# A change to a kernel

A Trainium2 kernel in raw Bass. Each change is traced through the code before it is run; then its result is given, and at the end why.

## The inputs

The reference program's inputs, by name, type and shape:

~~~text
L0_attn_x: float32 [2, 4096, 256]
L0_attn_sin: float32 [1024, 16]
L0_attn_cos: float32 [1024, 16]
L0_attn_decay: float32 [16, 2, 1]
L0_attn_Wq: float32 [256, 256]
L0_attn_Wv: float32 [256, 256]
L0_attn_Wo: float32 [256, 256]
L0_attn_Wg: float32 [256, 256]
L0_attn_ln_g: float32 [256]
L0_attn_ln_b: float32 [256]
L0_ffn_gate_W: float32 [256, 8]
L0_ffn_W1: float32 [8, 256, 512]
L0_ffn_b1: float32 [8, 512]
L0_ffn_W2: float32 [8, 512, 256]
L0_ffn_b2: float32 [8, 256]
~~~

## The kernel

This version passes the check below. Parts that the changes do not touch are left out, as marked.

~~~python
from contextlib import ExitStack
import concourse.bass as bass
from concourse import mybir
F32 = mybir.dt.float32
F16 = mybir.dt.float16
U32 = mybir.dt.uint32
I32 = mybir.dt.int32
ALU = mybir.AluOpType
ACT = mybir.ActivationFunctionType
AX_X = mybir.AxisListType.X
P = 128
D = 256
DC = D // P
E = 8
HID = 512
HC = HID // P
TOKENS = 8192
BLK = 512
NB = TOKENS // BLK
BLOCKS_PER_SEQ = 8
S = BLK // P
TILE = 256
TS = TILE // P
REGION = TOKENS + TILE
TILES = (2 * TOKENS + E * (TILE - 1)) // TILE
ROW = 528
ROWF = ROW // 2
META = 2 * D // 2
NO_TOKEN = 20000.0
WSCALE = 64.0
LN_EPS = 1e-05
W_Q, W_V, W_G, W_O = range(4)
def wait(eng, sem, value, beside=None):
    if not isinstance(value, int) or value > 0:
        if beside is not None and not isinstance(value, int):
            eng.wait_ge(*beside)
        eng.wait_ge(sem, value)
def build_attend(nc, io, keep):
    x1, wf16, m8, count_acc = keep["x1"], keep["wf16"], keep["m8"], keep["count_acc"]
    region = io["region"]
    with ExitStack() as ctx:
        def sb(name, shape, dt):
            return ctx.enter_context(nc.sbuf_tensor(name, shape, dt))
        def sem(name):
            return ctx.enter_context(nc.semaphore(name))
# ... lines 46 to 57 left out
        gate_w = sb("gate_w", [P, DC, E], F32)
        wa_hi = sb("wa_hi", [P, 4, DC, D], F16)
        wa_lo = sb("wa_lo", [P, 4, DC, D], F16)
        xT32 = [sb(f"xT32_{u}", [P, DC * BLK], F32) for u in range(2)]
        xT_hi = sb("xT_hi", [P, DC, BLK], F16)
# ... lines 63 to 65 left out
        y = sb("y", [P, DC, BLK], F32)
        gate = [sb(f"gate_{u}", [P, DC * BLK], F32) for u in range(2)]
        wa32 = gate[1][:, :].rearrange("p (w d) -> p w d", w=4)
        yn = sb("yn", [P, DC * BLK], F32)
        z_hi = sb("z_hi", [P, DC, BLK], F16)
        z_lo = sb("z_lo", [P, DC, BLK], F16)
        row = [sb(f"row_{u}", [P, S, ROWF], F32) for u in range(2)]
        x1_new = [sb(f"x1_new_{u}", [P, S * D], F32) for u in range(2)]
        x1T = sb("x1T", [P, DC * BLK], F32)
        wf32 = sb("wf32", [P, DC * HID], F32)
        bn_y = sb("bn_y", [P, S, 6], F32)
        mv_y = sb("mv_y", [P, S, 2], F32)
        rs_y = sb("rs_y", [P, 3, S], F32)
        bn_x = sb("bn_x", [P, S, 6], F32)
        mv_x = sb("mv_x", [P, S, 2], F32)
        rs_x = sb("rs_x", [P, 3, S], F32)
        logits = sb("logits", [P, S, E], F32)
        m8_new = sb("m8_new", [P, S, E], F32)
        i8 = sb("i8", [P, S, E], U32)
        chosen = sb("chosen", [P, 2, S], F32)
        onehot = sb("onehot", [P, 2, S, E], F32)
        mask = sb("mask", [P, S, E], F16)
        block_sum = sb("block_sum", [P, E], F32)
        position = sb("position", [P, S, E], F32)
        picked = sb("picked", [P, 2, S, E], F32)
        slot = [sb(f"slot_{u}", [P, 2, S], U32) for u in range(2)]
        token = sb("token", [P, S], F32)
        ps_a = ctx.enter_context(nc.psum_tensor("ps_a", [P, 3 * BLK], F32))
        ps_b = ctx.enter_context(nc.psum_tensor("ps_b", [P, 3 * BLK], F32))
        ps_t = ctx.enter_context(nc.psum_tensor("ps_t", [P, 2 * BLK], F32))
        vqg = [ps_a, ps_b]
        yT = ps_a[:, 0:2 * BLK]
        ps_logits = ps_a[:, 2 * BLK:2 * BLK + S * E]
        ps_pos = ps_a[:, 2 * BLK + 64:2 * BLK + 64 + S * E]
        par_in = sem("par_in")
# ... lines 101 to 105 left out
        scattered = [sem("scattered_0"), sem("scattered_1")]
        set_done = sem("set_done")
        wa_hi_done = sem("wa_hi_done")
        wa_lo_done = sem("wa_lo_done")
# ... lines 110 to 113 left out
        scanned = sem("scanned")
        gated = sem("gated")
        y_done = sem("y_done")
        carried = sem("carried")
# ... lines 118 to 127 left out
        yn_by_channel = sem("yn_by_channel")
        affine = sem("affine")
        z_done = sem("z_done")
        zhi_done = sem("zhi_done")
        zlo_done = sem("zlo_done")
        out_projected = sem("out_projected")
        residual = sem("residual")
        x1_done = sem("x1_done")
        row_hi = sem("row_hi")
        row_lo = sem("row_lo")
        x1_by_channel = sem("x1_by_channel")
        x1T_done = sem("x1T_done")
        routed = sem("routed")
        logits_read = sem("logits_read")
        top_done = sem("top_done")
        top_kept = sem("top_kept")
        index_done = sem("index_done")
        chosen_done = sem("chosen_done")
        onehot_done = sem("onehot_done")
        mask_done = sem("mask_done")
        summed = sem("summed")
        counted = sem("counted")
        pos_done = sem("pos_done")
        pos_read = sem("pos_read")
        picked_done = sem("picked_done")
        slots_done = sem("slots_done")
        meta_done = sem("meta_done")
        token_next = sem("token_next")
        wf_scaled = sem("wf_scaled")
        wf_hi_done = sem("wf_hi_done")
        wf_lo_done = sem("wf_lo_done")
        N_PAR = 9
        def pipeline(eng, step):
            for i in range(4):
                step(i // 2, i % 2, True, i >= 1, i >= 2, i >= 3)
            with eng.Fori(2, NB // 2 - 1) as j:
                for u in range(2):
                    step(j, u, True, True, True, True)
            for u in range(2):
                step(NB // 2 - 1, u, True, True, True, True)
            step(NB // 2, 0, False, True, True, True)
            step(NB // 2, 1, False, False, True, True)
            step(NB // 2 + 1, 0, False, False, False, True)
        block = ctx.enter_context(nc.Block())
        @block.sync
        def _(sp):
# ... lines 174 to 179 left out
            def keep_x1(b, u):
                sp.dma_start(x1[:, bass.ds(b * S * D, S * D)], x1_new[u][:, :]).then_inc(x1_kept[u], 16)
            def load(j, u):
                i = 2 * j + u
                wait(sp, x_hi, i - 1)
                wait(sp, x_lo, i - 1)
                sp.dma_start(xT32[u][:, :], io["xT"][i]).then_inc(xT_in[u], 16)
                if isinstance(i, int) and i < 2:
                    wait(sp, wa_lo_done, i)
                    sp.dma_start(wa32[:, :, :], io["wa"][i]).then_inc(wa_in[u], 16)
                if not (isinstance(i, int) and i == 0):
                    load_tokens(i - 1, 1 - u)
            def load_tokens(b, u):
                wait(sp, x1_done, b - 1)
                sp.dma_start(x_tok[u][:, :].rearrange("p (s d) -> p s d", s=S),
                             io["x_tok"][b]).then_inc(xtok_in[u], 16)
                if not (isinstance(b, int) and b < 2):
                    keep_x1(b - 2, u)
            for i in range(4):
# ... lines 199 to 209 left out
        def _(pe):
            pe.wait_ge(par_in, 16 * N_PAR)
            pe.wait_ge(wa_lo_done, 2)
            pe.wait_ge(set_done, 1)
            def project(c, parts=(0, 1, 2)):
                for n in parts:
                    w = (W_V, W_Q, W_G)[n]
                    dst = vqg[c][:, n * BLK:(n + 1) * BLK]
                    m = 0
                    for k in range(DC):
                        for a, b in ((wa_hi, xT_hi), (wa_lo, xT_hi), (wa_hi, xT_lo)):
                            last = nc.tensor.matmul(dst, a[:, w, k, c * P:(c + 1) * P], b[:, k, :],
                                                    start=(m == 0), stop=(m == 3 * DC - 1))
                            m += 1
                if 2 in parts:
                    last.then_inc(projected, 1)
            def enter(i):
                wait(pe, x_hi, i + 1)
                wait(pe, x_lo, i + 1)
                wait(pe, y_done, 2 * i - 1)
                project(1, (0,))
            enter(0)
            project(1, (1,))
            def step(j, u, now, prev, prev2, prev3):
                i = 2 * j + u
                more = now and not (isinstance(i, int) and i == NB - 1)
                if now:
                    project(1, (2,))
                if prev3:
                    wait(pe, mask_done, i - 2)
                    wait(pe, counted, i - 3)
                    for s in range(S):
                        dst = ps_pos[:, s * E:(s + 1) * E]
# ... lines 243 to 246 left out
                    last.then_inc(pos_done, 1)
                if prev:
                    wait(pe, y_normed, i)
                    wait(pe, residual, i - 1)
                    for c in range(DC):
                        for s in range(S):
                            last = nc.tensor.transpose(
                                ps_t[:, c * BLK + s * P:c * BLK + (s + 1) * P],
                                yn[:, s * D + c * P:s * D + (c + 1) * P], ident[:, :])
                    last.then_inc(yn_by_channel, 1)
                if now:
                    if prev3:
                        wait(pe, pos_read, i - 2)
                    project(0)
                if prev:
                    wait(pe, zlo_done, i)
                    for s in range(S):
                        m = 0
                        for c in range(DC):
                            for a, b in ((z_hi, wa_hi), (z_lo, wa_hi), (z_hi, wa_lo)):
                                last = nc.tensor.matmul(ps_t[:, s * D:(s + 1) * D], a[:, c, s * P:(s + 1) * P],
                                                        b[:, W_O, c, :], start=(m == 0), stop=(m == 3 * DC - 1))
                                m += 1
                    last.then_inc(out_projected, 1)
                if now:
                    wait(pe, y_done, 2 * i + 2)
                    for s in range(S):
                        for c in range(DC):
                            last = nc.tensor.transpose(yT[:, s * D + c * P:s * D + (c + 1) * P],
                                                       y[:, c, s * P:(s + 1) * P], ident[:, :])
                    last.then_inc(y_by_token, 1)
                if more:
                    enter(i + 1)
                if prev2:
                    wait(pe, x1_done, i - 1)
                    if prev:
                        wait(pe, residual, i)
                    for c in range(DC):
                        for s in range(S):
                            last = nc.tensor.transpose(
                                ps_t[:, c * BLK + s * P:c * BLK + (s + 1) * P],
                                x1_new[u][:, s * D + c * P:s * D + (c + 1) * P], ident[:, :])
                    last.then_inc(x1_by_channel, 1)
                if more:
                    project(1, (1,))
                if prev2:
                    wait(pe, x1T_done, i - 1)
                    if not now:
                        wait(pe, pos_read, i - 2)
                    for s in range(S):
                        for c in range(DC):
                            last = nc.tensor.matmul(ps_logits[:, s * E:(s + 1) * E],
                                                    x1T[:, c * BLK + s * P:c * BLK + (s + 1) * P],
                                                    gate_w[:, c, :], start=(c == 0), stop=(c == DC - 1))
                    last.then_inc(routed, 1)
            pipeline(pe, step)
        @block.vector
        def _(dve):
# ... lines 305 to 311 left out
            for u in range(2):
                last = v.memset(row[u][:, :, :], 0.0)
            last.then_inc(set_done, 1)
            dve.wait_ge(par_in, 16 * N_PAR)
            dve.wait_ge(set_done, 1)
            v.tensor_scalar(ln_gb[:, :, :], ln_gb[:, :, :], 0.5 / WSCALE, None, ALU.mult).then_inc(set_done, 1)
            for h in range(2):
                dve.wait_ge(wa_hi_done, h + 1)
                v.scalar_tensor_tensor(out=wa_lo[:, :, h, :], in0=wa32[:, :, :], scalar=WSCALE,
                                       in1=wa_hi[:, :, h, :], op0=ALU.mult,
                                       op1=ALU.subtract).then_inc(wa_lo_done, 1)
            def retain(i, u, c):
                n = 1 - c
                wait(dve, projected, 2 * i + n + 1)
                wait(dve, carried, 2 * i + n - 1)
                if n == 0:
                    wait(dve, y_by_token, i)
                v.tensor_tensor_scan(y[:, c, :], lam[:, c:c + 1].broadcast_to([P, BLK]),
                                     vqg[c][:, 0:BLK], carry[:, c:c + 1], ALU.mult,
                                     ALU.add).then_inc(scanned, 1)
                wait(dve, tanh_done, 2 * i + n + 1)
                g = gate[u][:, c * BLK:(c + 1) * BLK]
                v.scalar_tensor_tensor(out=g, in0=g, scalar=1.0, in1=vqg[c][:, 2 * BLK:3 * BLK],
                                       op0=ALU.add, op1=ALU.mult).then_inc(gated, 1)
                wait(dve, scanned, 2 * i + n + 1)
                v.tensor_scalar(carry[:, c:c + 1], y[:, c, BLK - 1:BLK], keep_state[:, bass.ds(i + 1, 1)], None,
                                ALU.mult).then_inc(carried, 1)
                wait(dve, carried, 2 * i + n + 1)
                v.scalar_tensor_tensor(out=y[:, c, :], in0=vqg[c][:, BLK:2 * BLK],
                                       scalar=1.0 / (WSCALE * WSCALE), in1=y[:, c, :],
                                       op0=ALU.mult, op1=ALU.mult).then_inc(y_done, 1)
            def step(j, u, now, prev, prev2, prev3):
                i = 2 * j + u
                b = i - 2
                if prev3:
                    wait(dve, pos_done, b)
                    v.tensor_tensor(position[:, :, :], ps_pos.rearrange("p (s e) -> p s e", s=S),
                                    region_base[:, :].unsqueeze(1).broadcast_to([P, S, E]),
                                    ALU.add).then_inc(pos_read, 1)
                if now:
                    retain(i, u, 1)
                if prev3:
                    wait(dve, summed, b)
                    v.tensor_tensor(count_acc[:, :], count_acc[:, :], block_sum[:, :], ALU.add).then_inc(counted, 1)
                    wait(dve, pos_read, b)
                    v.tensor_tensor(picked[:, :, :, :], onehot[:, :, :, :],
                                    position[:, :, :].unsqueeze(1).broadcast_to([P, 2, S, E]),
                                    ALU.mult).then_inc(picked_done, 1)
                    wait(dve, picked_done, b)
                    with nc.allow_low_precision("row numbers are whole and below 2^24"):
                        v.tensor_reduce(slot[1 - u][:, :, :], picked[:, :, :, :], AX_X, ALU.add).then_inc(slots_done, 1)
                if prev:
                    wait(dve, affine, 2 * i)
                    wait(dve, gated, 2 * i)
                    v.tensor_tensor(yn[:, :], yn[:, :], gate[1 - u][:, :], ALU.mult).then_inc(z_done, 1)
                if prev:
                    wait(dve, zhi_done, i)
                    wait(dve, out_projected, i - 1)
                    v.tensor_tensor(z_lo[:, :, :], yn[:, :].rearrange("p (c t) -> p c t", c=DC),
                                    z_hi[:, :, :], ALU.subtract).then_inc(zlo_done, 1)
                if now:
                    retain(i, u, 0)
                if prev:
                    wait(dve, out_projected, i)
                    wait(dve, xtok_in[1 - u], 16 * (j + u))
                    t = x_tok[1 - u]
                    v.scalar_tensor_tensor(out=t[:, :], in0=ps_t[:, :], scalar=1.0 / WSCALE, in1=t[:, :],
                                           op0=ALU.mult, op1=ALU.add).then_inc(residual, 1)
                if now:
                    wait(dve, rstd_y, i)
                    wait(dve, y_by_token, i + 1)
                    for s in range(S):
                        last = v.bn_stats(bn_y[:, s, :], yT[:, s * D:(s + 1) * D])
                    last.then_inc(bn_y_done, 1)
                    wait(dve, bn_y_done, i + 1, beside=(set_done, 1))
                    for s in range(S):
                        last = v.bn_aggr(mv_y[:, s, :], bn_y[:, s, :])
                    last.then_inc(stats_y, 1)
                if prev:
                    wait(dve, rstd_x, i - 1)
                    wait(dve, residual, i)
                    for s in range(S):
                        last = v.bn_stats(bn_x[:, s, :], t[:, s * D:(s + 1) * D])
                    last.then_inc(bn_x_done, 1)
                    wait(dve, bn_x_done, i, beside=(set_done, 1))
                    for s in range(S):
                        last = v.bn_aggr(mv_x[:, s, :], bn_x[:, s, :])
                    last.then_inc(stats_x, 1)
                if prev2:
                    wait(dve, row_hi, i - 1)
                    rowh = row[u][:, :, :].bitcast(F16)
                    v.tensor_tensor(rowh[:, :, D:2 * D],
                                    x1_new[u][:, :].rearrange("p (s d) -> p s d", s=S),
                                    rowh[:, :, 0:D], ALU.subtract).then_inc(row_lo, 1)
                if prev2:
                    wait(dve, routed, b + 1)
                    wait(dve, top_kept, b)
                    v.tensor_copy(logits[:, :, :], ps_logits.rearrange("p (s e) -> p s e", s=S)
                                  ).then_inc(logits_read, 1)
                    wait(dve, logits_read, b + 1, beside=(set_done, 1))
                    for s in range(S):
                        last = v.max(m8_new[:, s, :], logits[:, s, :])
                    last.then_inc(top_done, 1)
                    wait(dve, top_done, b + 1, beside=(set_done, 1))
                    for s in range(S):
                        last = v.max_index(i8[:, s, :], m8_new[:, s, :], logits[:, s, :])
                    last.then_inc(index_done, 1)
                    wait(dve, index_done, b + 1)
                    wait(dve, meta_done, b)
                    v.tensor_copy(chosen[:, :, :], i8[:, :, 0:2].rearrange("p s k -> p k s")
                                  ).then_inc(chosen_done, 1)
                    wait(dve, chosen_done, b + 1)
                    v.tensor_tensor(onehot[:, :, :, :],
                                    iota_e[:, :].unsqueeze(1).unsqueeze(1).broadcast_to([P, 2, S, E]),
                                    chosen[:, :, :].unsqueeze(3).broadcast_to([P, 2, S, E]),
                                    ALU.is_equal).then_inc(onehot_done, 1)
                    wait(dve, onehot_done, b + 1)
                    v.tensor_tensor(mask[:, :, :], onehot[:, 0, :, :], onehot[:, 1, :, :],
                                    ALU.add).then_inc(mask_done, 1)
                    wait(dve, mask_done, b + 1)
                    v.tensor_reduce(block_sum[:, :], mask[:, :, :].rearrange("p s e -> p e s"), AX_X,
                                    ALU.add).then_inc(summed, 1)
            pipeline(dve, step)
        @block.scalar
        def _(act):
            a = nc.scalar
            for h in range(2):
                act.wait_ge(wa_in[h], 16)
                a.activation(wa_hi[:, :, h, :], wa32[:, :, :], ACT.Copy, scale=WSCALE).then_inc(wa_hi_done, 1)
            def split_x(b, u, loads):
                wait(act, xT_in[u], 16 * loads)
                wait(act, projected, 2 * b)
                a.activation(xT_hi[:, :, :], xT32[u][:, :].rearrange("p (c t) -> p c t", c=DC),
                             ACT.Copy).then_inc(x_hi, 1)
            split_x(0, 0, 1)
            def step(j, u, now, prev, prev2, prev3):
                i = 2 * j + u
                if now:
                    wait(act, projected, 2 * i + 1)
                    wait(act, z_done, i - 1)
                    a.activation(gate[u][:, BLK:2 * BLK], ps_b[:, 2 * BLK:3 * BLK], ACT.Tanh,
                                 scale=0.5 / WSCALE).then_inc(tanh_done, 1)
                if prev:
                    wait(act, yn_by_channel, i)
                    wait(act, set_done, 2)
                    for c in range(DC):
                        a.activation(yn[:, c * BLK:(c + 1) * BLK], ps_t[:, c * BLK:(c + 1) * BLK], ACT.Identity,
                                     scale=ln_gb[:, 0, c:c + 1], bias=ln_gb[:, 1, c:c + 1]).then_inc(affine, 1)
                if prev:
                    wait(act, z_done, i)
                    wait(act, out_projected, i - 1)
                    a.activation(z_hi[:, :, :], yn[:, :].rearrange("p (c t) -> p c t", c=DC),
                                 ACT.Copy).then_inc(zhi_done, 1)
                if now:
                    wait(act, projected, 2 * i + 2)
                    a.activation(gate[u][:, 0:BLK], ps_a[:, 2 * BLK:3 * BLK], ACT.Tanh,
                                 scale=0.5 / WSCALE).then_inc(tanh_done, 1)
                    if not (isinstance(i, int) and i == NB - 1):
                        split_x(i + 1, 1 - u, j + u + 1)
                if now:
                    wait(act, wf_lo_done, i)
                    act.dma_start(wf32[:, :], io["wf"][i]).then_inc(wf_in, 16)
                if prev2:
                    wait(act, rstd_x, i - 1)
                    wait(act, x1_by_channel, i - 3)
                    wait(act, row_lo, i - 3)
                    wait(act, x1_kept[u], 16 * (j - 1))
                    for s in range(S):
                        last = a.activation(x1_new[u][:, s * D:(s + 1) * D], x_tok[u][:, s * D:(s + 1) * D],
                                            ACT.Identity, scale=rs_x[:, 1, s:s + 1], bias=rs_x[:, 2, s:s + 1])
                    last.then_inc(x1_done, 1)
                    wait(act, x1_done, i - 1)
                    wait(act, scattered[u], 128 * (j - 1))
                    wait(act, set_done, 1)
                    a.activation(row[u][:, :, :].bitcast(F16)[:, :, 0:D],
                                 x1_new[u][:, :].rearrange("p (s d) -> p s d", s=S),
                                 ACT.Copy).then_inc(row_hi, 1)
                if now:
                    wait(act, wf_in, 16 * (i + 1))
                    a.activation(wf32[:, :], wf32[:, :], ACT.Copy, scale=WSCALE).then_inc(wf_scaled, 1)
                if prev2:
                    wait(act, x1_by_channel, i - 1)
                    wait(act, routed, i - 2)
                    a.activation(x1T[:, :], ps_t[:, :], ACT.Copy).then_inc(x1T_done, 1)
                if now:
                    wait(act, wf_scaled, i + 1)
                    a.activation(wf16[:, bass.ds(j * 4 * DC * HID + u * 2 * DC * HID, DC * HID)], wf32[:, :],
                                 ACT.Copy).then_inc(wf_hi_done, 1)
                    wait(act, rstd_y, i + 1)
                    wait(act, zlo_done, i)
                    for s in range(S):
                        last = a.activation(yn[:, s * D:(s + 1) * D], yT[:, s * D:(s + 1) * D], ACT.Identity,
                                            scale=rs_y[:, 1, s:s + 1], bias=rs_y[:, 2, s:s + 1])
                    last.then_inc(y_normed, 1)
            pipeline(act, step)
        @block.gpsimd
        def _(pool):
            g = nc.gpsimd
            pool.wait_ge(par_in, 16 * N_PAR)
            pool.wait_ge(set_done, 1)
            zeros_set = (set_done, 1)
            def split_x(b, u):
                wait(pool, x_hi, b + 1)
                wait(pool, projected, 2 * b)
                g.tensor_tensor(xT_lo[:, :, :], xT32[u][:, :].rearrange("p (c t) -> p c t", c=DC),
                                xT_hi[:, :, :], ALU.subtract).then_inc(x_lo, 1)
            g.tensor_copy(token[:, :], token0[:, :]).then_inc(token_next, 1)
            split_x(0, 0)
            def rstd(mv, rs, stepped, done, n):
                g.tensor_tensor(rs[:, 2, :], mv[:, :, 0], minus_one[:, :], ALU.mult)
                g.tensor_tensor(rs[:, 0, :], mv[:, :, 1], eps[:, :], ALU.add).then_inc(stepped, 1)
                wait(pool, stepped, 2 * n + 1)
                g.tensor_tensor(rs[:, 1, :], rs[:, 0, :], half_pow[:, :], ALU.pow).then_inc(stepped, 1)
                wait(pool, stepped, 2 * n + 2)
                g.tensor_tensor(rs[:, 2, :], rs[:, 2, :], rs[:, 1, :], ALU.mult).then_inc(done, 1)
            def scatter(u, k):
                for s in range(S):
                    g.indirect_dma_start(region, bass.IndirectOffsetOnAxis(slot[u][:, k, s:s + 1], 0),
                                         row[u][:, s, :].bitcast(F16), None).then_inc(scattered[u], 16)
            def step(j, u, now, prev, prev2, prev3):
                i = 2 * j + u
                b = i - 2
                if prev3:
                    wait(pool, meta_done, b)
                    g.tensor_tensor(token[:, :], token[:, :], blk[:, :], ALU.add).then_inc(token_next, 1)
                    wait(pool, slots_done, b, beside=zeros_set)
                    wait(pool, row_lo, b, beside=zeros_set)
                    scatter(1 - u, 0)
                if now and not (isinstance(i, int) and i == NB - 1):
                    split_x(i + 1, 1 - u)
                if prev3:
                    scatter(1 - u, 1)
                if now:
                    wait(pool, stats_y, i + 1)
                    wait(pool, y_normed, i)
                    rstd(mv_y, rs_y, rstd_y_step, rstd_y, i)
                if prev2:
                    wait(pool, chosen_done, b + 1, beside=zeros_set)
                    g.tensor_copy(m8[:, bass.ds(b * S * E, S * E)],
                                  m8_new[:, :, :].rearrange("p s e -> p (s e)")).then_inc(top_kept, 1)
                    wait(pool, row_hi, b + 1, beside=zeros_set)
                    wait(pool, token_next, b + 1, beside=zeros_set)
                    g.tensor_copy(row[u][:, :, META], token[:, :])
                    g.tensor_copy(row[u][:, :, META + 1], chosen[:, 1, :]).then_inc(meta_done, 1)
                if prev:
                    wait(pool, stats_x, i)
                    wait(pool, x1_done, i - 1)
                    rstd(mv_x, rs_x, rstd_x_step, rstd_x, i - 1)
                if now:
                    wait(pool, wf_hi_done, i + 1)
                    base = j * 4 * DC * HID + u * 2 * DC * HID
                    g.tensor_tensor(wf16[:, bass.ds(base + DC * HID, DC * HID)], wf32[:, :],
                                    wf16[:, bass.ds(base, DC * HID)], ALU.subtract).then_inc(wf_lo_done, 1)
            pipeline(pool, step)
            for u in range(2):
                pool.wait_ge(scattered[u], 128 * NB // 2)
def build_experts(nc, io, keep):
    wf16, m8, count_acc, tri_ones, cw = (keep[n] for n in ("wf16", "m8", "count_acc", "tri_ones", "cw"))
    region, outputs = io["region"], io["outputs"]
    NT = NB * S
    WE = 4 * DC * HID
    with ExitStack() as ctx:
        def sb(name, shape, dt):
            return ctx.enter_context(nc.sbuf_tensor(name, shape, dt))
        def psum(name, shape, dt):
            return ctx.enter_context(nc.psum_tensor(name, shape, dt))
        def sem(name):
            return ctx.enter_context(nc.semaphore(name))
# ... lines 580 to 638 left out
        N_PAR = 5
        def pipeline(eng, step):
            for t in range(4):
                step(t // 2, t % 2, True, True)
            with eng.Fori(2, TILES // 2) as j:
                for u in range(2):
                    step(j, u, True, True)
            step(TILES // 2, 0, True, False)
            step(TILES // 2, 1, False, False)
# ... lines 648 to 663 left out
            def load(j, u):
                t = 2 * j + u
                wait(sp, x_transposed, t - 1)
                wait(sp, second_done, t - 1)
                first = sp.value_load(offset_i[0:1, bass.ds(t, 1)], min_val=0, max_val=E * REGION)
                sp.dma_start(rows[u][:, :, :].bitcast(F16),
                             region[bass.ds(first, TILE), :].rearrange("(s p) w -> p s w", p=P)
                             ).then_inc(rows_in[u], 16)
# ... lines 672 to 677 left out
        @block.tensor
        def _(pe):
            nc.tensor.matmul(ps_n[:, :], tri_ones[:, 1, :], count_acc[:, :], start=True,
                             stop=True).then_inc(total_slots, 1)
            pe.wait_ge(par_in, 16 * N_PAR)
            def transpose_rows(t, u, loads):
                wait(pe, rows_in[u], 16 * loads)
                wait(pe, x_copied, t)
                src = rows[u][:, :, :].bitcast(F16)
                for half in range(2):
                    for k in range(DC):
                        for s in range(TS):
                            at = (half * DC + k) * TILE + s * P
                            last = nc.tensor.transpose(ps_x[:, at:at + P],
                                                       src[:, s, half * D + k * P:half * D + (k + 1) * P],
                                                       ident16[:, :])
                last.then_inc(x_transposed, 1)
            transpose_rows(0, 0, 1)
            def step(j, u, now, after):
                t = 2 * j + u
                if now:
                    e = pe.value_load(expert_i[0:1, bass.ds(t, 1)], min_val=0, max_val=E - 1)
                    wait(pe, x_copied, t + 1)
                    wait(pe, relu_done, 2 * (t - 1))
                    for c in range(HC):
                        m = 0
# ... lines 704 to 715 left out
                if not (isinstance(t, int) and t == 0):
                    e = pe.value_load(expert_i[0:1, bass.ds(t - 1, 1)], min_val=0, max_val=E - 1)
                    wait(pe, h_lo_done, t)
                    wait(pe, y_ready, t - 2)
                    for s in range(TS):
                        m = 0
# ... lines 722 to 732 left out
        def _(dve):
            v = nc.vector
            steps = [0]
            def link(ins):
                steps[0] += 1
                ins.then_inc(table_step, 1)
                dve.wait_ge(table_step, steps[0])
# ... lines 740 to 764 left out
            def take_x(t, u):
                wait(dve, x_transposed, t + 1)
                wait(dve, hidden, 2 * (t - 1))
                v.tensor_copy(xT[u][:, :], ps_x[:, :]).then_inc(x_copied, 1)
            take_x(0, 0)
            m8v = m8[:, :].rearrange("p (t e) -> p t e", e=E)
            v.tensor_tensor(dif[:, :, :], m8v, m8v[:, :, 0:1].broadcast_to([P, NT, E]), ALU.subtract).then_inc(dif_done, 1)
            dve.wait_ge(exp_done, 1)
            link(v.tensor_reduce(total[:, :], dif[:, :, :], AX_X, ALU.add))
# ... lines 774 to 780 left out
            def step(j, u, now, after):
                t = 2 * j + u
                if now:
# ... lines 784 to 786 left out
                    v.tensor_scalar(is_second[u][:, :], rows[u][:, :, META + 1], expert_f[:, bass.ds(t, 1)],
                                    float(TOKENS), ALU.is_equal, ALU.mult).then_inc(second_done, 1)
                if after:
                    take_x(t + 1, 1 - u)
                if now:
                    wait(dve, h_hi_done, t + 1)
                    wait(dve, projected, t - 1)
                    v.tensor_tensor(h_lo[u][:, :], h[u][:, :], h_hi[u][:, :], ALU.subtract).then_inc(h_lo_done, 1)
                if not (isinstance(t, int) and t == 0):
                    e = dve.value_load(expert_i[0:1, bass.ds(t - 1, 1)], min_val=0, max_val=E - 1)
# ... lines 797 to 799 left out
                    v.scalar_tensor_tensor(out=y_out[1 - u][:, :].rearrange("p (s d) -> p s d", s=TS),
                                           in0=ps_y[1 - u][:, :].rearrange("p (s d) -> p s d", s=TS),
                                           scalar=1.0 / WSCALE,
                                           in1=b2[:, bass.ds(e * D, D)].unsqueeze(1).broadcast_to([P, TS, D]),
                                           op0=ALU.mult, op1=ALU.add).then_inc(y_ready, 1)
            pipeline(dve, step)
        @block.scalar
        def _(act):
# ... lines 808 to 811 left out
            def step(j, u, now, after):
# ... lines 813 to 825 left out
                wait(act, projected, t - 1)
                a.activation(h_hi[u][:, :], h[u][:, :], ACT.Copy).then_inc(h_hi_done, 1)
            pipeline(act, step)
        @block.gpsimd
        def _(pool):
            pool.wait_ge(table_done, 1)
            table_set = (table_done, 1)
            def step(j, u, now, after):
# ... lines 834 to 839 left out
                nc.gpsimd.tensor_tensor(dest_f[:, :], is_second[1 - u][:, :], token[1 - u][:, :],
                                        ALU.add).then_inc(dest_f_done, 1)
                wait(pool, dest_f_done, t, beside=table_set)
                nc.gpsimd.tensor_copy(dest[1 - u][:, :], dest_f[:, :]).then_inc(dest_done, 1)
                wait(pool, dest_done, t, beside=table_set)
                wait(pool, y_ready, t, beside=table_set)
                for s in range(TS):
                    nc.gpsimd.indirect_dma_start(outputs, bass.IndirectOffsetOnAxis(dest[1 - u][:, s:s + 1], 0),
# ... lines 848 to 853 left out
def build_combine(nc, io, keep):
# ... lines 855 to 857 left out
    BUFS = 4
    with ExitStack() as ctx:
        def sb(name, shape, dt):
            return ctx.enter_context(nc.sbuf_tensor(name, shape, dt))
        def sem(name):
            return ctx.enter_context(nc.semaphore(name))
# ... lines 864 to 875 left out
        set_done = sem("set_done_2")
# ... lines 877 to 884 left out
        def pipeline(eng, step):
            for u in range(BUFS):
                step(0, u, True, u >= 1, u >= 2)
            with eng.Fori(1, NB // BUFS) as j:
                for u in range(BUFS):
                    step(j, u, True, True, True)
            step(NB // BUFS, 0, False, True, True)
            step(NB // BUFS, 1, False, False, True)
        block = ctx.enter_context(nc.Block())
        @block.sync
        def _(sp):
            def step(j, u, now, prev, prev2):
                if now:
                    wait(sp, norm_done, BUFS * (j - 1) + u + 1)
                    sp.dma_start(first[u][:, :, :], y2[0, j * BUFS + u]).then_inc(first_in[u], 16)
                    sp.dma_start(second[u][:, :, :], y2[1, j * BUFS + u]).then_inc(second_in[u], 16)
            pipeline(sp, step)
        @block.vector
        def _(dve):
            v = nc.vector
            v.memset(eps[:, :], LN_EPS / 4)
            v.memset(minus_one[:, :], -1.0)
            v.memset(half_pow[:, :], -0.5).then_inc(set_done, 1)
            def step(j, u, now, prev, prev2):
                i = BUFS * j + u
                w = u % 2
# ... lines 911 to 919 left out
                if prev:
                    if not now:
                        wait(dve, rstd, i - 2)
                    wait(dve, bn_done, i, beside=(set_done, 1))
                    for s in range(S):
                        last = v.bn_aggr(mv[1 - w][:, s, :], bn[1 - w][:, s, :])
# ... lines 926 to 937 left out
        def _(pool):
            g = nc.gpsimd
            pool.wait_ge(set_done, 1)
            def step(j, u, now, prev, prev2):
                i = BUFS * j + u
                if prev:
                    w = (u + 1) % 2
                    wait(pool, stats, i)
                    wait(pool, norm_done, i - 2)
                    g.tensor_tensor(rs[w][:, 2, :], mv[w][:, :, 0], minus_one[:, :], ALU.mult)
                    g.tensor_tensor(rs[w][:, 0, :], mv[w][:, :, 1], eps[:, :], ALU.add).then_inc(rstd_step, 1)
                    wait(pool, rstd_step, 2 * i - 1)
                    g.tensor_tensor(rs[w][:, 1, :], rs[w][:, 0, :], half_pow[:, :], ALU.pow).then_inc(rstd_step, 1)
                    wait(pool, rstd_step, 2 * i)
                    g.tensor_tensor(rs[w][:, 2, :], rs[w][:, 2, :], rs[w][:, 1, :], ALU.mult).then_inc(rstd, 1)
            pipeline(pool, step)
        @block.scalar
        def _(act):
            a = nc.scalar
            def step(j, u, now, prev, prev2):
                i = BUFS * j + u
                if now:
# ... lines 960 to 977 left out
def build(nc, io):
    io["region"] = nc.dram_tensor("region", [E * REGION + TILE, ROW], F16, kind="Internal").ap()
    io["outputs"] = nc.dram_tensor("outputs", [2 * TOKENS, D], F32, kind="Internal").ap()
    with ExitStack() as ctx:
        keep = {
            "x1": ctx.enter_context(nc.sbuf_tensor("x1", [P, NB * S * D], F32)),
            "wf16": ctx.enter_context(nc.sbuf_tensor("wf16", [P, E * 4 * DC * HID], F16)),
            "m8": ctx.enter_context(nc.sbuf_tensor("m8", [P, NB * S * E], F32)),
            "count_acc": ctx.enter_context(nc.sbuf_tensor("count_acc", [P, E], F16)),
            "tri_ones": ctx.enter_context(nc.sbuf_tensor("tri_ones", [P, 2, P], F16)),
# ... lines 988 to 992 left out
def kernel(**inputs):
# ... lines 994 to 997 left out
    arrays = {
# ... lines 999 to 1012 left out
        "iota_e": np.tile(np.arange(E, dtype=np.float32), (P, 1)),
        "region_base": np.tile(np.arange(E, dtype=np.float32) * REGION, (P, 1)),
        "tile_iota": np.tile(np.arange(TILES, dtype=np.float32), (P, 1)),
        "token0": (np.arange(P)[:, None] + P * np.arange(S)[None, :]).astype(np.float32),
        "keep_state": np.tile((np.arange(NB + 1) % BLOCKS_PER_SEQ != 0).astype(np.float32), (P, 1)),
# ... lines 1018 to 1020 left out
    io = {n: nc.dram_tensor(n + "_in", a.shape, mybir.dt.from_np(a.dtype), kind="ExternalInput").ap()
          for n, a in arrays.items()}
    io["out"] = nc.dram_tensor("out", [TOKENS, D], F32, kind="ExternalOutput").ap()
# ... lines 1024 to 1027 left out
~~~

## The check

Each version is built for the chip and then run in the instruction-level simulator with its race detector on. The run must end, and the outputs must be finite and agree with the reference within bounds. A version can fail by a data race, a semaphore race, a deadlock, NaN or inf, wrong values, a read of memory that it has not written, or a refusal by the build. The simulator fills memory that was never written with NaN and refuses most reads of bytes that still belong to an earlier tile. The race detector takes semaphore waits and drains, with what follows from them, as order. Queue order serves between TensorE's matmuls and transposes, except in the row-tile case below; on another engine it does not order a compute instruction's write after an earlier compute instruction's read, whatever the distance. It also counts as data races, when nothing orders them, two engines on one PSUM bank and 32-partition quadrant, reads included; two matmuls from different row tiles of one tiling mode into one bank and quadrant; and two Pool instructions in which different Q7 cores both read or both write the same 16 partitions, the cores being counted from each operand's start partition. A wait on an engine's compute instruction covers its earlier compute instructions. Most reads of SBUF or PSUM bytes last written under another tensor's name are refused, padding included.

## Change 1, to the kernel above

~~~diff
--- before.py
+++ after.py
@@ -79,7 +79,6 @@
         bn_x = sb("bn_x", [P, S, 6], F32)
         mv_x = sb("mv_x", [P, S, 2], F32)
         rs_x = sb("rs_x", [P, 3, S], F32)
-        logits = sb("logits", [P, S, E], F32)
         m8_new = sb("m8_new", [P, S, E], F32)
         i8 = sb("i8", [P, S, E], U32)
         chosen = sb("chosen", [P, 2, S], F32)
@@ -138,7 +137,6 @@
         x1_by_channel = sem("x1_by_channel")
         x1T_done = sem("x1T_done")
         routed = sem("routed")
-        logits_read = sem("logits_read")
         top_done = sem("top_done")
         top_kept = sem("top_kept")
         index_done = sem("index_done")
@@ -259,11 +257,13 @@
                         wait(pe, pos_read, i - 2)
                     project(0)
                 if prev:
-                    wait(pe, zlo_done, i)
+                    wait(pe, zlo_done, 2 * i - 1)
                     for s in range(S):
                         m = 0
                         for c in range(DC):
-                            for a, b in ((z_hi, wa_hi), (z_lo, wa_hi), (z_hi, wa_lo)):
+                            for a, b in ((z_hi, wa_hi), (z_hi, wa_lo), (z_lo, wa_hi)):
+                                if s == 0 and c == 1 and a is z_lo:
+                                    wait(pe, zlo_done, 2 * i)
                                 last = nc.tensor.matmul(ps_t[:, s * D:(s + 1) * D], a[:, c, s * P:(s + 1) * P],
                                                         b[:, W_O, c, :], start=(m == 0), stop=(m == 3 * DC - 1))
                                 m += 1
@@ -350,6 +350,12 @@
                                     ALU.add).then_inc(pos_read, 1)
                 if now:
                     retain(i, u, 1)
+                if prev:
+                    wait(dve, gated, 2 * i)
+                    for c in range(DC):
+                        half = slice(c * BLK, (c + 1) * BLK)
+                        wait(dve, affine, 2 * i - 1 + c)
+                        v.tensor_tensor(yn[:, half], yn[:, half], gate[1 - u][:, half], ALU.mult).then_inc(z_done, 1)
                 if prev3:
                     wait(dve, summed, b)
                     v.tensor_tensor(count_acc[:, :], count_acc[:, :], block_sum[:, :], ALU.add).then_inc(counted, 1)
@@ -361,14 +367,11 @@
                     with nc.allow_low_precision("row numbers are whole and below 2^24"):
                         v.tensor_reduce(slot[1 - u][:, :, :], picked[:, :, :, :], AX_X, ALU.add).then_inc(slots_done, 1)
                 if prev:
-                    wait(dve, affine, 2 * i)
-                    wait(dve, gated, 2 * i)
-                    v.tensor_tensor(yn[:, :], yn[:, :], gate[1 - u][:, :], ALU.mult).then_inc(z_done, 1)
-                if prev:
-                    wait(dve, zhi_done, i)
                     wait(dve, out_projected, i - 1)
-                    v.tensor_tensor(z_lo[:, :, :], yn[:, :].rearrange("p (c t) -> p c t", c=DC),
-                                    z_hi[:, :, :], ALU.subtract).then_inc(zlo_done, 1)
+                    for c in range(DC):
+                        wait(dve, zhi_done, 2 * i - 1 + c)
+                        v.tensor_tensor(z_lo[:, c, :], yn[:, c * BLK:(c + 1) * BLK], z_hi[:, c, :],
+                                        ALU.subtract).then_inc(zlo_done, 1)
                 if now:
                     retain(i, u, 0)
                 if prev:
@@ -398,33 +401,33 @@
                         last = v.bn_aggr(mv_x[:, s, :], bn_x[:, s, :])
                     last.then_inc(stats_x, 1)
                 if prev2:
-                    wait(dve, row_hi, i - 1)
                     rowh = row[u][:, :, :].bitcast(F16)
-                    v.tensor_tensor(rowh[:, :, D:2 * D],
-                                    x1_new[u][:, :].rearrange("p (s d) -> p s d", s=S),
-                                    rowh[:, :, 0:D], ALU.subtract).then_inc(row_lo, 1)
-                if prev2:
+                    def row_low(s):
+                        return v.tensor_tensor(rowh[:, s, D:2 * D], x1_new[u][:, s * D:(s + 1) * D],
+                                               rowh[:, s, 0:D], ALU.subtract)
                     wait(dve, routed, b + 1)
                     wait(dve, top_kept, b)
-                    v.tensor_copy(logits[:, :, :], ps_logits.rearrange("p (s e) -> p s e", s=S)
-                                  ).then_inc(logits_read, 1)
-                    wait(dve, logits_read, b + 1, beside=(set_done, 1))
-                    for s in range(S):
-                        last = v.max(m8_new[:, s, :], logits[:, s, :])
+                    for s in range(S):
+                        last = v.max(m8_new[:, s, :], ps_logits[:, s * E:(s + 1) * E])
                     last.then_inc(top_done, 1)
+                    wait(dve, row_hi, b + 1)
+                    row_low(0)
                     wait(dve, top_done, b + 1, beside=(set_done, 1))
                     for s in range(S):
-                        last = v.max_index(i8[:, s, :], m8_new[:, s, :], logits[:, s, :])
+                        last = v.max_index(i8[:, s, :], m8_new[:, s, :], ps_logits[:, s * E:(s + 1) * E])
                     last.then_inc(index_done, 1)
+                    row_low(1)
                     wait(dve, index_done, b + 1)
                     wait(dve, meta_done, b)
                     v.tensor_copy(chosen[:, :, :], i8[:, :, 0:2].rearrange("p s k -> p k s")
                                   ).then_inc(chosen_done, 1)
+                    row_low(2)
                     wait(dve, chosen_done, b + 1)
                     v.tensor_tensor(onehot[:, :, :, :],
                                     iota_e[:, :].unsqueeze(1).unsqueeze(1).broadcast_to([P, 2, S, E]),
                                     chosen[:, :, :].unsqueeze(3).broadcast_to([P, 2, S, E]),
                                     ALU.is_equal).then_inc(onehot_done, 1)
+                    row_low(3).then_inc(row_lo, 1)
                     wait(dve, onehot_done, b + 1)
                     v.tensor_tensor(mask[:, :, :], onehot[:, 0, :, :], onehot[:, 1, :, :],
                                     ALU.add).then_inc(mask_done, 1)
@@ -448,7 +451,7 @@
                 i = 2 * j + u
                 if now:
                     wait(act, projected, 2 * i + 1)
-                    wait(act, z_done, i - 1)
+                    wait(act, z_done, 2 * i - 2)
                     a.activation(gate[u][:, BLK:2 * BLK], ps_b[:, 2 * BLK:3 * BLK], ACT.Tanh,
                                  scale=0.5 / WSCALE).then_inc(tanh_done, 1)
                 if prev:
@@ -458,10 +461,10 @@
                         a.activation(yn[:, c * BLK:(c + 1) * BLK], ps_t[:, c * BLK:(c + 1) * BLK], ACT.Identity,
                                      scale=ln_gb[:, 0, c:c + 1], bias=ln_gb[:, 1, c:c + 1]).then_inc(affine, 1)
                 if prev:
-                    wait(act, z_done, i)
                     wait(act, out_projected, i - 1)
-                    a.activation(z_hi[:, :, :], yn[:, :].rearrange("p (c t) -> p c t", c=DC),
-                                 ACT.Copy).then_inc(zhi_done, 1)
+                    for c in range(DC):
+                        wait(act, z_done, 2 * i - 1 + c)
+                        a.activation(z_hi[:, c, :], yn[:, c * BLK:(c + 1) * BLK], ACT.Copy).then_inc(zhi_done, 1)
                 if now:
                     wait(act, projected, 2 * i + 2)
                     a.activation(gate[u][:, 0:BLK], ps_a[:, 2 * BLK:3 * BLK], ACT.Tanh,
@@ -498,7 +501,7 @@
                     a.activation(wf16[:, bass.ds(j * 4 * DC * HID + u * 2 * DC * HID, DC * HID)], wf32[:, :],
                                  ACT.Copy).then_inc(wf_hi_done, 1)
                     wait(act, rstd_y, i + 1)
-                    wait(act, zlo_done, i)
+                    wait(act, zlo_done, 2 * i)
                     for s in range(S):
                         last = a.activation(yn[:, s * D:(s + 1) * D], yT[:, s * D:(s + 1) * D], ACT.Identity,
                                             scale=rs_y[:, 1, s:s + 1], bias=rs_y[:, 2, s:s + 1])
@@ -545,6 +548,10 @@
                     wait(pool, stats_y, i + 1)
                     wait(pool, y_normed, i)
                     rstd(mv_y, rs_y, rstd_y_step, rstd_y, i)
+                    wait(pool, wf_hi_done, i + 1)
+                    base = j * 4 * DC * HID + u * 2 * DC * HID
+                    g.tensor_tensor(wf16[:, bass.ds(base + DC * HID, DC * HID)], wf32[:, :],
+                                    wf16[:, bass.ds(base, DC * HID)], ALU.subtract).then_inc(wf_lo_done, 1)
                 if prev2:
                     wait(pool, chosen_done, b + 1, beside=zeros_set)
                     g.tensor_copy(m8[:, bass.ds(b * S * E, S * E)],
@@ -557,11 +564,6 @@
                     wait(pool, stats_x, i)
                     wait(pool, x1_done, i - 1)
                     rstd(mv_x, rs_x, rstd_x_step, rstd_x, i - 1)
-                if now:
-                    wait(pool, wf_hi_done, i + 1)
-                    base = j * 4 * DC * HID + u * 2 * DC * HID
-                    g.tensor_tensor(wf16[:, bass.ds(base + DC * HID, DC * HID)], wf32[:, :],
-                                    wf16[:, bass.ds(base, DC * HID)], ALU.subtract).then_inc(wf_lo_done, 1)
             pipeline(pool, step)
             for u in range(2):
                 pool.wait_ge(scattered[u], 128 * NB // 2)
~~~

### Trace

1. The diff in order.
 - `logits` (SBUF) and the semaphore `logits_read` go away.
 - PE output projection: `zlo_done` now counts two per block. The wait at the top is for `2 * i - 1`. The product order becomes (z_hi, wa_hi), (z_hi, wa_lo), (z_lo, wa_hi), and a wait for `2 * i` stands at s=0, c=1 before the z_lo product.
 - DVE: the product `yn * gate[1 - u]` moves ahead of the count and slot work, in two halves, with `z_done` two per block. `z_lo` is made in two halves.
 - DVE router: `max` and `max_index` read `ps_logits` (ps_a's third bank) directly. The low-half row subtraction is split into `row_low(0..3)` and spread between the router's instructions. `row_lo` comes with the last.
 - ACT: the waits on `z_done` and `zlo_done` are rescaled, and `z_hi` is written in halves, with `zhi_done` two per block.
 - Pool: the `wf16` low half moves from the end of the step to after `rstd_y`.

2. `logits` and `logits_read`: do any users remain? In the printed lines the writer, the wait and both readers are all replaced. `v.max(m8_new[:, s, :], ps_logits[...])` has one PSUM input. `max_index` takes `m8_new` from SBUF and the scores from PSUM. The Trainium skill's page on PSUM allows VectorE one PSUM tensor input and reads of any dtype, so both operands are legal.

3. Can PE or ACT touch ps_a's third bank while `max_index` still reads it? At step i the DVE waits `routed` for b+1 = i-1. After that, PE's next write to the bank is the position matmuls of step i+1, behind `wait(pe, mask_done, i - 2)`, whose value there is i-1. `mask_done` number i-1 follows `onehot_done`, `chosen_done` and `index_done` of the same step, hence both reads. `project(1, (2,))` before it writes ps_b. ACT's tanh from that bank at i+1 waits `projected` 2i+4, later still. ACT's `y_normed` reads only yT, in the first two banks. `wait(pe, mask_done, i - 2)` settles it.

4. Router hazards on DVE itself. `m8_new` is rewritten after `top_kept` b, and the earlier `max_index` read is covered by the earlier `index_done` wait. `max_index` waits `top_done`, and the `chosen` copy waits `index_done`. None of these depended on `logits_read`.

5. `row_low`: it reads `x1_new[u]` and `rowh[:, s, 0:D]` after `wait(dve, row_hi, b + 1)`, which is i-1 as before. It writes f16 columns 256..511, that is float columns 128..255, while Pool writes floats 256 and 257. Only `row_low(3)` increments, but a wait on it covers the three earlier ones, so the scatter's `row_lo` wait and ACT's `row_lo` i-3 both hold. Old scatters are cleared by ACT's `scattered[u]` wait ahead of `row_hi`. Sound.

6. Can the moves make a cycle? Pool at step i now waits `wf_hi_done` i+1 ahead of `top_kept`. ACT reaches that after `x1_by_channel` i-1, which needs `residual` i and `x1_done` i-1. Those need `rstd_x` i-1 from Pool step i-1, and x_lo from `split_x`, which Pool issues before `rstd_y`. `routed` i-2 is of PE step i-1. DVE's residual comes before its `top_kept` wait. So nothing there waits on Pool's later part of step i. The earlier z product waits `affine`, which needs `yn_by_channel` i. That needs `mask_done` i-2 and `counted` i-3, both from DVE step i-1. Pool's `slots_done` wait therefore only becomes later, and no cycle closes.

7. Counts. At i=1: z gives `z_done` 1, 2; ACT waits 1 and 2; `zhi_done` 1, 2; `zlo_done` 1, 2. At i=9: 17 and 18. At i=16, the drain step: 31 and 32. The tanh writing `gate[u]` at step i waits `z_done` 2i-2, the total after step i-1, where that buffer was read. `y_normed` waits `zlo_done` 2i, behind which lies `zhi_done` 2i, so ACT's own reads of `yn` are covered too. The scaling agrees everywhere.

8. `z_hi` overwritten early? ACT waits `out_projected` i-1, and DVE's previous z_lo reads precede that through `zlo_done`. Each half of `yn` waits its own `z_done`. Closed.

9. PE's first wait, `wait(pe, zlo_done, 2 * i - 1)`: what does it cover? That increment is from the DVE's c=0 subtraction, which itself waited `zhi_done` 2i-1 + 0. So it proves z_lo half 0 and z_hi half 0. Both z products precede it on DVE, so `affine` 2i is also behind it and both ps_t banks are free of ACT's reads.

10. Which half is read before the second wait? At s=0:
 - c=0: z_hi[:, 0], z_hi[:, 0], z_lo[:, 0]. All covered.
 - c=1: the first triple entry is `(z_hi, wa_hi)`. The test `a is z_lo` is false, so no wait is issued and the matmul reads z_hi[:, 1, 0:128]. The second entry `(z_hi, wa_lo)` reads the same bytes. Only at the third entry does `wait(pe, zlo_done, 2 * i)` run.

 Those two reads need ACT's second Copy, which gives `zhi_done` 2i. PE never waits on `zhi_done`.

11. Does something else order it? At i=1: `zhi_done` 1 lets DVE issue z_lo half 0, giving `zlo_done` 1. Meanwhile ACT runs its second Copy, toward `zhi_done` 2. `zlo_done` 1 says nothing about that Copy, because only z_lo half 1 waits `zhi_done` 2. PE's intervening waits in this step (`y_normed`, `residual`, `pos_read`) concern earlier ACT and DVE work. Its next wait on a semaphore that ACT itself raises, x_hi i+2, comes after the projection. So ACT's write of z_hi[:, 1, :] and PE's reads of its first 128 columns at s=0 are unordered, in every block from i=1 to 16. In time the Copy and the half subtraction run side by side, yet timing is no order for the detector.

12. Other places: s≥1 comes after the wait for 2i, so later reads are covered. The Pool `wf16` move keeps `wf_hi_done` i+1, and ACT's reload of wf32 waits `wf_lo_done` i, so no further fault appears there.

13. Weighing: the router's PSUM reads, the row split, the moves and the rescaled counts all hold. The one fault is PE's use of z_hi's second half behind a wait that proves only the first half. It is unordered on every schedule from the first projected block on. No build refusal or hang precedes it. The forecast is a data race between ACT's `z_hi[:, 1, :]` write and the output-projection matmul.

Verdict before the run: it fails with a data race (chance of passing: 4 in 100).

### Result

The version failed with a data race.

~~~text
RaceCondition: Single-core race (core 0)
READ(z_hi) without proper synchronization with prior op WRITE(z_hi) which is Activation instruction #18, but this READ is only synchronized with Activation instructions through #17.
Prior Instruction I-1932 : ACT Activation wait:S[z_done]>=2 out=[dt.float16@z_hi_set+512:[[1024, 128], [1, 512]]] in=[dt.float32@yn_set+512:[[1024, 128], [1, 512]], 0, 1, 0] func=ActivationFunctionType.Copy  update:S[zhi_done]++1
Current Instruction I-247 :  PE Matmult out=[dt.float32@ps_t_set:[[1024, 128], [1, 256]]] in=[dt.float16@wa_hi_set+1792:[[2048, 128], [1, 256]], dt.float16@z_hi_set+512:[[1024, 128], [1, 128]]] start_tensor_calc=False stop_tensor_calc=False tile_size=(128, 128) tile_position=(0, 0) 
~~~

## Trying a fix

Steps 10 and 11 found it: the prior op, Activation #18, is the second `z_hi` Copy (`z_done` >= 2, offset 512), and I-247 reads `z_hi` from offset 512 with `wa_hi`, synchronized only through #17. The repair must put `zhi_done` 2i before the c=1 products at s=0; waiting there keeps the later `zlo_done` wait.

~~~diff
--- before.py
+++ after.py
@@ -262,4 +262,6 @@
                         m = 0
                         for c in range(DC):
+                            if s == 0 and c == 1:
+                                wait(pe, zhi_done, 2 * i)
                             for a, b in ((z_hi, wa_hi), (z_hi, wa_lo), (z_lo, wa_hi)):
                                 if s == 0 and c == 1 and a is z_lo:
~~~

`zhi_done` 2i comes with ACT's second Copy, so both early reads of `z_hi[:, 1]` follow it. The next `zhi_done` increment stands behind `out_projected` i, which follows this wait, so no semaphore race opens. ACT's Copy needs only `z_done` 2i and `out_projected` i-1, not this projection, so no cycle closes. What remains is a later fault hidden by the first, for example in the router's direct PSUM reads; the recount found none. Chance of passing: 88 in 100.

The patched version passed the check.

The run confirms that one wait on ACT's second Copy ends the race, and no hidden fault showed in the simulator; the patched version was not run on a chip. It cures the fault and adds no more order than the c=1 products need. At s=0 the c=0 products may still run before that Copy ends, and the `zlo_done` 2i wait stays at the `z_lo` product. No part of the change is given up.

## Why change 1 failed

The deciding rule, from the Trainium skill's architecture overview, is that engines synchronize only through semaphores, and by the message PE's waits here reach Activation instructions only through #17; the overview calls unsynchronized access a real hazard. In the kernel before the change, one `zlo_done` i stood behind one `zhi_done` i for both halves. On a chip the matmul could take old `z_hi` bytes; how often timing would allow it is not run.

The trace in hindsight. Steps 9 to 11 decided it and hold. The message confirms the pair at i=1; races at later blocks are not run. The remark in step 11 that the Copy and the half subtraction run side by side is a guess about time, and the finding does not need it. The patched version keeps the direct PSUM reads by `max` and `max_index`, the rescaled counts, the moved `wf16` work and the split row subtraction in the places the change gave it, so the closures in steps 2 to 8 and 12 hold in the simulator.

To carry over. When a whole-tensor handoff is split into halves, list for each half the first read of every operand, and check that the waits before it, with what follows from them, cover the writer of that half of that operand, not only the writer of the other half or of a companion tensor.
